# A change to a kernel

A Trainium2 kernel in raw Bass. Each change is traced through the code before it is run; then its result is given, and at the end why.

## The inputs

From the reference program:

~~~python
kernel_name = 'mk_adaln_d1_jaxref_r4_cf4cc1'
~~~

The reference program's inputs, by name, type and shape:

~~~text
L0_attn_x: float32 [4, 2048, 256]
L0_attn_Wq: float32 [256, 256]
L0_attn_Wk: float32 [256, 256]
L0_attn_Wv: float32 [256, 256]
L0_attn_Wo: float32 [256, 256]
L0_ffn_norm_gamma: float32 [256]
L0_ffn_slot_norm_gamma: float32 [256]
L0_ffn_slot_embeds: float32 [8, 128, 256]
L0_ffn_w1: float32 [8, 256, 1024]
L0_ffn_b1: float32 [8, 1024]
L0_ffn_w2: float32 [8, 1024, 256]
L0_ffn_b2: float32 [8, 256]
L0_c: float32 [4, 256]
L0_wmod: float32 [256, 1536]
~~~

## The kernel

This version passes the check below. Parts that the changes do not touch are left out, as marked.

~~~python
import concourse.bass as bass
from concourse import mybir
from contextlib import ExitStack
import numpy as np
B, T, D = 4, 2048, 256
H, HD = 16, 16
P = 128
NT = T // P
NC = 4
CH = T // NC
KD = D // P
E, S, HID = 8, 128, 1024
M = E * S
JH = HID // P
PARTS = 3
Q_PART = [0, 0, 1, 1, 0, 2]
K_PART = [0, 1, 0, 1, 2, 0]
SLOTS = len(Q_PART)
KROWS = SLOTS * HD
BROWS = KROWS + PARTS
MU = 36
NMX = 3
NST = 3
LN_EPS = 1e-5
NEG = -1e30
LOWEST = -3e38
SCALE = HD ** -0.5
CHUNK_OF_QUAD = [0, 1, 1, 2, 2, 2, 3, 3, 3, 3]
FIRST_QUAD = [0, 1, 3, 6]
LAST_QUAD = [0, 2, 5, 9]
SQ = len(CHUNK_OF_QUAD)
UNITS_OF_QUAD = [3 if q in LAST_QUAD else 4 for q in range(SQ)]
FIRST_UNIT = [sum(UNITS_OF_QUAD[:q]) for q in range(SQ)]
SU = sum(UNITS_OF_QUAD)
WEIGH_AFTER = {FIRST_UNIT[q] + 1: q - 1 for q in range(1, SQ)}
EVAC_AFTER = {5: 0, 12: 1, 23: 2}
TURN_AFTER = {2: 3, 8: 0, 15: 1, 26: 2}
ROWS_AFTER = 34
MAXES_AHEAD = 3
MAXES_BY = [min(MU, MAXES_AHEAD + (8 * (u + 1)) // 7) for u in range(SU)]
NEGMAX_AFTER = MAXES_BY.index(MU)
DVE_LINKS_B = 73
def max_units():
    for c in range(NC):
        yield c, "diag", 0, 0
        yield c, "odd", 0, 0
        yield c, "even", 0, 0
        for kc in range(c):
            for r in range(4):
                yield c, "full", r, kc
FIRST_MAX_OF_LATER_HALF = [c for c, *_ in max_units()].index(NC // 2)
def adaln_block(nc, x, Wq, Wk, Wv, Wo, norm_gamma, slot_gamma, slot_embeds, w1, b1, w2, b2, cond, wmod,
                rope_cos, rope_sin, ident_in, mask_in, maskT_in, out):
    f32, bf16 = mybir.dt.float32, mybir.dt.bfloat16
    ALU, ACT, AX = mybir.AluOpType, mybir.ActivationFunctionType, mybir.AxisListType
    assert B & (B - 1) == 0
    x1_park = nc.dram_tensor("x1_park", (B, P, NT * D), f32, kind="Internal").ap()
    nc.disable_value_cache = True
    ctx = ExitStack()
    with ctx:
        def sb(name, shape, dt=f32):
            return ctx.enter_context(nc.sbuf_tensor(name, shape, dt))
        def sem(name):
            return ctx.enter_context(nc.semaphore(name))
# ... lines 65 to 73 left out
        identb = sb("identb", [P, P], bf16)
        maskTb = sb("maskTb", [P, P], bf16)
# ... lines 76 to 91 left out
        negp = sb("negp", [P, PARTS, NT], bf16)
        nrow = sb("nrow", [PARTS * NT, 3, P], bf16)
        rden = sb("rden", [P, NT])
        negc = sb("negc", [P, NT])
        negM = sb("negM", [P, E])
        dsum = sb("dsum", [P, E])
        maxM = sb("maxM", [P, E, NC])
        dsum2 = sb("dsum2", [P, E, 2])
        rcd = sb("rcd", [P, 2])
        diag = sb("diag", [P, 4, P])
        R1 = sb("R1", [P, 16384])
        R2 = sb("R2", [P, 16896])
        R3 = sb("R3", [P, 4112])
        R4 = sb("R4", [P, 4096])
        def view(r, a, n, dt=f32):
            v = r[:, a:a + n]
            return v if dt == f32 else v.bitcast(dt)
        QS = view(R1, 0, 6144, bf16).rearrange("p (s f t) -> p s f t", s=PARTS, f=2)
        KS = view(R1, 6144, 6144, bf16).rearrange("p (s f t) -> p s f t", s=PARTS, f=2)
        qst = [view(R1, 12288, 1024, bf16), view(R1, 13312, 1024, bf16), view(R2, 0, 1024, bf16)]
        kst = [view(R1, 14336, 1024, bf16), view(R1, 15360, 1024, bf16), view(R2, 1024, 1024, bf16)]
        Eb = [view(R2, 2048 + 512 * i, 512) for i in range(8)]
        outT = [view(R2, 6144 + 512 * i, 512) for i in range(2)]
        vh = [view(R2, 7168 + 512 * i, 512).rearrange("p (t c) -> p t c", c=32) for i in range(3)]
        vall = view(R2, 8704, 4096).rearrange("p (t d) -> p t d", d=D)
        cosT = [view(R2, a, 512) for a in (16384, 12800, 13312, 13824)]
        sinT = [view(R2, 14336 + CH * c, 512) for c in range(NC)]
        xres = view(R2, 12800, 4096).rearrange("p (t d) -> p t d", d=D)
        rope_ab = [view(R2, 4096 * i, 2048).rearrange("p (n t) -> p n t", t=CH) for i in range(2)]
        rope_r = [view(R2, 2048 + 4096 * i, 1024).rearrange("p (f t) -> p f t", f=2) for i in range(2)]
        rope_r2 = [view(R2, 3072 + 4096 * i, 1024).rearrange("p (f t) -> p f t", f=2) for i in range(2)]
        hT = view(R3, 0, 4096).rearrange("p (k t) -> p k t", k=KD)
        xh = view(R1, 12288, 4096).rearrange("p (t d) -> p t d", d=D)
        otok = view(R4, 0, 4096).rearrange("p (t d) -> p t d", d=D)
        OT = hT
        osum = view(R3, 0, NT * (HD + 1)).rearrange("p (t i) -> p t i", i=HD + 1)
        xn = otok
        xnT = hT
        L = view(R1, 0, 16384).rearrange("p (n m) -> p n m", m=M)
        EcT = view(R2, 0, 16384).rearrange("p (e t) -> p e t", e=E)
        unused = view(R2, 16384, 512, bf16)
        negcb = view(R3, 0, 2048)
        negMb = view(R3, 2048, 1024)
        rdb = view(R3, 3072, 1024)
        slotsT = view(R3, 0, 2048).rearrange("p (k m) -> p k m", k=KD)
        eo = view(R3, 2048, E * (D + 1)).rearrange("p (e d) -> p e d", e=E)
        gate_next, gate_sign, gate_mag = (view(R3, D * i, D) for i in range(3))
        NR = 3
        w1s = [view(R1, 4096 * i, 2048).rearrange("p (k h) -> p k h", k=KD) for i in range(NR)]
        w2s = [view(R1, 4096 * i + 2048, 2048).rearrange("p (j d) -> p j d", j=JH) for i in range(NR)]
        b2b = view(R1, 12288, 2048).rearrange("p (e d) -> p e d", e=E)
        hTe = [view(R1, 14336 + 1024 * i, 1024).rearrange("p (j s) -> p j s", j=JH) for i in range(2)]
        x1 = otok
        ps = ctx.enter_context(nc.psum_tensor("ps", [P, 8, 512], f32))
        s_w = sem("weights_loaded")
        s_const = sem("constants_made")
        s_pt = sem("prologue_pe_done")
        s_pe_ = sem("prologue_evacuated")
        s_x = [sem(f"x_loaded{c}") for c in range(NC)]
        s_cs = [sem(f"rope_tables_loaded{c}") for c in range(NC)]
        s_silu = sem("silu_of_batch_ready")
        s_modp = sem("modulation_in_psum")
        s_mod = sem("modulation_ready")
        s_xh = sem("xhat_ready")
        s_tp = sem("transposed_in_psum")
        s_te = sem("transposed_evacuated")
        s_qk = sem("qk_in_psum")
        s_rab = sem("rope_products_ready")
        s_rr = sem("roped_ready")
        s_p0 = sem("first_part_ready")
        s_r2 = sem("first_rest_ready")
        s_p1 = sem("second_part_ready")
        s_p2 = sem("third_part_ready_q")
        s_p2k = sem("third_part_ready_k")
        s_ldf = sem("first_stack_half_loaded")
        s_v = sem("v_in_psum")
        s_vf = sem("v_evacuated")
        s_kone = sem("head_buffers_preset")
        s_ld = [sem(f"stack_loaded{i}") for i in range(3)]
        s_bias = [sem(f"max_rows_loaded{i}") for i in range(3)]
        s_mx = sem("max_block_in_psum")
        s_mxf = sem("max_block_reduced")
        s_nm = sem("negmax_parts_ready")
        s_nt = sem("negmax_transposed")
        s_nc = sem("negmax_rows_ready")
        s_st = sem("score_pair_in_psum")
        s_ex = sem("exponentials_ready")
        s_pvq = sem("quad_weighted")
        s_ev = sem("chunk_evacuated")
        s_ot = sem("output_transposed")
        s_oc = sem("output_groups_summed")
        s_on = sem("head_output_ready")
        s_vh = sem("head_v_ready")
        s_xr = sem("residual_loaded")
        s_pj = sem("projection_in_psum")
        s_x1 = sem("x1_ready")
        s_h0 = sem("ln2_scaled")
        s_h1 = sem("ln2_modulated")
        s_sq = sem("squares_summed")
        s_xn = sem("xn_ready")
        s_park = sem("x1_parked")
        s_L = sem("logits_in_psum")
        s_Lc = sem("logits_copied")
        s_Lm = sem("logits_maxed")
        s_dg = sem("diagonal_built")
        s_bc = sem("broadcast_in_psum")
        s_be = sem("broadcast_evacuated")
        s_ltc = sem("logitsT_copied")
        s_lt = sem("logitsT_in_psum")
        s_lmx = sem("slot_max_ready")
        s_lsub = sem("combine_logits_shifted")
        s_ld1 = sem("dispatch_sums_ready")
# ... lines 204 to 208 left out
        s_sT = sem("slots_ready")
        s_ew = [sem(f"expert_weights_loaded{i}") for i in range(NR)]
        s_b2 = sem("b2_loaded")
        s_h = sem("hidden_in_psum")
        s_g = sem("gelu_ready")
        s_y = sem("expert_out_in_psum")
        s_eo = sem("expert_out_ready")
        s_cm = sem("combined_in_psum")
        s_o = sem("out_tile_ready")
        s_x1r = sem("x1_reloaded")
        s_turn = sem("batch_may_start")
        s_xfree = sem("x_may_be_loaded")
        s_out = sem("out_stored")
        s_dvb = sem("dve_own_batch")
        s_own_nm = sem("negmax_step")
# ... lines 224 to 231 left out
        def each_head(eng, body):
            body(0, 0, 0)
            with eng.Fori(0, 4) as t:
                for r in (1, 2, 3):
                    body(t * 3 + r, t + r // 3, r % 3)
            for g in (13, 14, 15):
                body(g, g // 3, g % 3)
        s_passed = {id(e): sem(f"passed_{n}") for n, e in enumerate((nc.tensor, nc.vector, nc.gpsimd, nc.sync))}
        def plain(eng):
            eng.sem_inc(s_passed[id(eng)], 1)
        USES = [6, 5, 5]
# ... lines 243 to 252 left out
        def _(sp):
# ... lines 254 to 261 left out
            sp.dma_start(gam16[:, :], norm_gamma.rearrange("(o d) -> o d", o=1).to_broadcast([P, D])).then_inc(s_w, 16)
            sp.dma_start(pb1[0:E * JH, :], b1.rearrange("e (j p) -> (e j) p", p=P)).then_inc(s_w, 16)
            sp.dma_start(pc[0:B, :], cond).then_inc(s_w, 16)
            sp.dma_start(pmask, mask_in).then_inc(s_w, 16)
# ... lines 266 to 268 left out
            def load_x(i):
                xi = x.rearrange("b (t p) d -> b p t d", p=P)[i].rearrange("o p t d -> p (o t) d")
                for c in range(NC):
                    sp.dma_start(xh[:, 4 * c:4 * c + 4, :], xi[:, 4 * c:4 * c + 4, :]).then_inc(s_x[c], 16)
            load_x(slice(0, 1))
            def load_tables(c):
                sp.dma_start(cosT[c], rope_cos[:, c * CH:(c + 1) * CH]).then_inc(s_cs[c], 16)
                sp.dma_start(sinT[c], rope_sin[:, c * CH:(c + 1) * CH]).then_inc(s_cs[c], 16)
            for c in range(NC):
                load_tables(c)
            nc.sync.sem_inc(s_out, 16)
            with nc.sync.Fori(0, B) as b:
                xb = x.rearrange("b (t p) d -> b p t d", p=P)[bass.ds(b, 1)].rearrange("o p t d -> p (o t) d")
                def load_stack(g, par, tokens=slice(0, T), loaded=None):
                    for j in range(SLOTS):
                        for dst, src, part in ((qst, QS, Q_PART[j]), (kst, KS, K_PART[j])):
                            sp.dma_start(dst[par][16 * j:16 * j + 16, tokens], src[8 * g:8 * g + 8, part, :, tokens]
                                         ).then_inc(loaded or s_ld[par], 16)
                def load_bias(par):
                    sp.dma_start(qst[par][KROWS:BROWS, :], nrow[:, par, :]).then_inc(s_bias[par], 16)
                sp.wait_ge(s_p2, b * 4 + 2)
                sp.wait_ge(s_p2k, b * 4 + 2)
# ... lines 291 to 295 left out
                sp.wait_ge(s_nc, b * 16 + 1)
                load_bias(0)
                for g in range(H):
                    if g + 2 < H:
                        if g:
                            sp.wait_ge(s_st, (b * 16 + g) * SU)
                        load_stack(g + 2, (g + 2) % 3)
                    if g + 1 < H:
                        sp.wait_ge(s_nc, b * 16 + g + 2)
                        load_bias((g + 1) % 3)
                    if g == 0:
                        sp.dma_start(xres, xb).then_inc(s_xr, 16)
                for c in range(NC):
                    sp.wait_ge(s_x1, b * 8 + 2 * c + 2)
                    sp.dma_start(x1_park[bass.ds(b, 1), :, 1024 * c:1024 * c + 1024].rearrange("o p d -> (o p) d"),
                                 xres[:, 4 * c:4 * c + 4, :].rearrange("p t d -> p (t d)")).then_inc(s_park, 16)
                def load_expert(e):
                    sp.dma_start(w1s[e % NR], w1[e].rearrange("(k p) h -> p k h", p=P)).then_inc(s_ew[e % NR], 16)
                    sp.dma_start(w2s[e % NR], w2[e].rearrange("(j p) d -> p j d", p=P)).then_inc(s_ew[e % NR], 16)
                for e in range(NR):
                    sp.wait_ge(s_sl, b * 16 + 4 * (e + 1))
                    load_expert(e)
                sp.wait_ge(s_sl, b * 16 + 16)
                sp.dma_start(b2b, b2.rearrange("(o e) d -> o e d", o=1).to_broadcast([P, E, D])).then_inc(s_b2, 16)
                sp.wait_ge(s_park, b * 64 + 64)
                sp.dma_start(R4[:, :], x1_park[bass.ds(b, 1), :, :].rearrange("o p d -> (o p) d")).then_inc(s_x1r, 16)
                for e in range(NR, E):
                    sp.wait_ge(s_y, b * 8 + e - NR + 1)
                    load_expert(e)
                sp.wait_ge(s_xfree, b + 1)
                plain(nc.sync)
                load_x(bass.ds((b + 1) & (B - 1), 1))
                for c in range(NC):
                    sp.wait_ge(s_cm, b * 16 + 4 * c + 4)
                    load_tables(c)
            for c in range(NC):
                sp.wait_ge(s_cs[c], (B + 1) * 32)
            sp.wait_ge(s_out, B * 16 * NC + 16)
            sp.wait_ge(s_park, B * 16 * NC)
        @block.tensor
        def _(pe):
            mm, tr = nc.tensor.matmul, nc.tensor.transpose
            pe.wait_ge(s_w, 16 * 15)
            pe.wait_ge(s_const, 1)
            for w in range(4):
                for k in range(KD):
                    for r in range(2):
                        tr(ps[:, w, (2 * k + r) * P:(2 * k + r + 1) * P], pw[:, w, r, k * P:(k + 1) * P], ident[:, :])
            for k in range(KD):
                tr(ps[:, 4, k * 4:k * 4 + 4], pc[0:B, k * P:(k + 1) * P], ident[0:B, 0:B])
            tr(ps[:, 5, 0:E * JH], pb1[0:E * JH, :], ident[0:E * JH, 0:E * JH]).then_inc(s_pt, 1)
            pe.wait_ge(s_pe_, 1)
            for k in range(KD):
                for e in range(E):
# ... lines 350 to 352 left out
            def modulation(k):
                pe.wait_ge(s_silu, k + 1)
                for n in range(3):
                    for f in range(KD):
                        mm(ps[:, n, :], silubc[:, f, :], wmod_sb[:, f, n * 512:(n + 1) * 512], start=f == 0, stop=f == 1)
                for q in range(4):
                    for f in range(KD):
                        last = mm(ps[:, 3, q:q + 1], wmod_sb[:, f, q * P:(q + 1) * P], silubc[:, f, 0:1],
                                  start=f == 0, stop=f == 1)
                last.then_inc(s_modp, 1)
            modulation(0)
            with nc.tensor.Fori(0, B) as b:
                pe.wait_ge(s_mod, b + 1)
                def transposes(c, src, done):
                    for k in range(KD):
                        pe.wait_ge(s_te, b * 24 + done + 2 * c + k - 1) if c else None
                        for r in range(4):
                            last = tr(ps[:, k, r * P:(r + 1) * P], src[:, 4 * c + r, k * P:(k + 1) * P], ident[:, :])
                        last.then_inc(s_tp, 1)
# ... lines 372 to 387 left out
                def values(i):
                    if i >= 2:
                        pe.wait_ge(s_vf, b * 8 + i - 1)
                    for r in range(2):
                        t = 2 * i + r
                        for k in range(KD):
                            last = mm(ps[:, 6 + i % 2, r * D:(r + 1) * D], hT[:, k, t * P:(t + 1) * P], wvT[:, k, :],
                                      start=k == 0, stop=k == 1)
                    last.then_inc(s_v, 1)
                def max_unit(G, par, u):
                    c, kind, r, kc = list(max_units())[u]
                    bank = NST + u % NMX
                    q, k = qst[par], kst[par]
                    pe.wait_ge(s_mxf, G * MU + (u + 1))
                    def qt(i):
                        return q[0:KROWS, i * P:(i + 1) * P]
                    if kind == "diag":
                        mm(ps[:, bank, :], identb[:, :], maskb[:, :, :].rearrange("p r t -> p (r t)"),
                           start=True, stop=True)
                        for i in range(4):
                            j = 4 * c + i
                            last = mm(ps[:, bank, i * P:(i + 1) * P], qt(j), k[0:KROWS, j * P:(j + 1) * P],
                                      start=False, stop=True, skip_group_check=True)
                    elif kind == "odd":
                        mm(ps[:, bank, 0:P], qt(4 * c + 1), k[0:KROWS, 4 * c * P:(4 * c + 1) * P], start=True, stop=True)
                        last = mm(ps[:, bank, P:4 * P], qt(4 * c + 3), k[0:KROWS, 4 * c * P:(4 * c + 3) * P],
                                  start=True, stop=True)
                    elif kind == "even":
                        last = mm(ps[:, bank, 0:2 * P], qt(4 * c + 2), k[0:KROWS, 4 * c * P:(4 * c + 2) * P],
                                  start=True, stop=True)
                    else:
                        last = mm(ps[:, bank, :], qt(4 * c + r), k[0:KROWS, kc * CH:(kc + 1) * CH], start=True, stop=True)
                    last.then_inc(s_mx, 1)
                def negmax_rows(G, n_ot):
                    pe.wait_ge(s_nm, G + 1)
                    if n_ot is not None:
                        pe.wait_ge(s_oc, n_ot)
                    plain(nc.tensor)
                    tr(ps[0:PARTS * NT, 7, 0:P // 2].bitcast(bf16), negp[:, :, :].rearrange("p s t -> p (s t)"),
                       identb[:, :]).then_inc(s_nt, 1)
                def score_unit(G, first, par, quad, i):
                    c = CHUNK_OF_QUAD[quad]
                    j0 = 4 * (quad - FIRST_QUAD[c])
                    u = FIRST_UNIT[quad] + i
                    if not (first and u < NST):
                        pe.wait_ge(s_ex, G * SU + (u + 1 - NST))
                    bank = ps[:, u % NST, :]
                    def one(j, at, r, on_diagonal=False):
                        i = mm(bank[:, at:at + CH - r * P], kst[par][0:BROWS, j * P:(j + 1) * P],
                               qst[par][0:BROWS, c * CH + r * P:(c + 1) * CH], start=True, stop=True)
                        if on_diagonal:
                            i = mm(bank[:, at:at + P], identb[:, :], maskTb[:, :], start=False, stop=True,
                                   skip_group_check=True)
                        return i
                    if quad != LAST_QUAD[c]:
                        last = one(j0 + i, 0, 0)
                    elif i == 0:
                        last = one(j0, 0, 0, True)
                    elif i == 1:
                        one(j0 + 1, 0, 1, True)
                        last = one(j0 + 3, 384, 3, True)
                    else:
                        last = one(j0 + 2, 0, 2, True)
                    last.then_inc(s_st, 1)
                def weigh(G, first, par, quad):
                    c = CHUNK_OF_QUAD[quad]
                    j0 = 4 * (quad - FIRST_QUAD[c])
                    diagonal = quad == LAST_QUAD[c]
                    if quad == FIRST_QUAD[c] and not (first and c == 0):
                        pe.wait_ge(s_ev, G * 4 + c)
                    if quad == 0:
                        pe.wait_ge(s_vh, G + 1)
                        mm(ps[:, 6, :], zerosb[:, :], maskb[:, :, :].rearrange("p r t -> p (r t)"),
                           start=True, stop=True)
                    pe.wait_ge(s_ex, G * SU + (FIRST_UNIT[quad] + UNITS_OF_QUAD[quad]))
                    e = Eb[4 * (quad % 2):4 * (quad % 2) + 4]
                    for r in range(4):
                        src = (e[0], e[1][:, 0:384], e[2][:, 0:256], e[1][:, 384:512])[r] if diagonal else e[r]
                        col = r * P if diagonal else 0
                        last = mm(ps[32 * r:32 * r + 32, 6, col:512], vh[par][:, j0 + r, :], src,
                                  start=(quad == FIRST_QUAD[c] and c > 0), stop=True, skip_group_check=True)
                    last.then_inc(s_pvq, 1)
                def output_transposes(G, c, Gnow, first_of_batch=False):
                    pe.wait_ge(s_ev, G * 4 + (c + 1))
                    pe.wait_ge(s_nc, Gnow + 1)
                    if not first_of_batch:
                        pe.wait_ge(s_oc, G * 4 + c)
                    for r in range(4):
                        last = tr(ps[:, 7, r * P:(r + 1) * P], outT[c % 2][:, r * P:(r + 1) * P], ident[:, :])
                    last.then_inc(s_ot, 1)
                for i in range(4):
                    values(i)
                pe.wait_ge(s_rab, b * 8 + 8)
                pe.wait_ge(s_ldf, (b + 1) * 192)
                for u in range(MU):
                    if u == FIRST_MAX_OF_LATER_HALF:
                        pe.wait_ge(s_ld[0], (b * USES[0] + 1) * 192)
                    if u % 8 == 4:
                        values(4 + u // 8)
# ... lines 487 to 489 left out
                def head(g, gq, par):
                    G = b * 16 + g
                    first, last_head = isinstance(g, int) and g == 0, isinstance(g, int) and g == 15
                    nxt, prv = (par + 1) % 3, (par + 2) % 3
                    m = 0
                    if not last_head:
                        ngq = gq + 1 if par == 2 else gq
                        pe.wait_ge(s_ld[nxt], (b * USES[nxt] + ngq + 1) * 192)
                        max_unit(G + 1, nxt, 0)
                        max_unit(G + 1, nxt, 1)
                    if not first:
                        weigh(G - 1, False, prv, SQ - 1)
                    if not last_head:
                        max_unit(G + 1, nxt, 2)
                        m = MAXES_AHEAD
                    pe.wait_ge(s_bias[par], (b * USES[par] + gq + 1) * 16)
                    pe.wait_ge(s_kone, b * 9 + 9)
                    for quad in range(SQ):
                        for i in range(UNITS_OF_QUAD[quad]):
                            u = FIRST_UNIT[quad] + i
                            score_unit(G, first, par, quad, i)
                            while not last_head and m < MAXES_BY[u]:
                                max_unit(G + 1, nxt, m)
                                m += 1
                            if u in WEIGH_AFTER:
                                weigh(G, first, par, WEIGH_AFTER[u])
                            if u in TURN_AFTER:
                                if TURN_AFTER[u] < 3:
                                    output_transposes(G, TURN_AFTER[u], G, first and TURN_AFTER[u] == 0)
                                elif not first:
                                    output_transposes(G - 1, 3, G)
                            if u == ROWS_AFTER and not last_head:
                                negmax_rows(G + 1, G * 4 + 3)
                    if last_head:
                        weigh(G, False, par, SQ - 1)
                        output_transposes(G, 3, G)
                each_head(nc.tensor, head)
                pe.wait_ge(s_on, b * 16 + 16)
                pe.wait_ge(s_ex, (b * 16 + 16) * SU)
                for c in range(NC):
                    transposes(c, otok, 8)
# ... lines 531 to 542 left out
                def turn_xn(c):
                    pe.wait_ge(s_xn, b * 4 + c + 1)
                    for k in range(KD):
                        pe.wait_ge(s_te, b * 24 + 16 + 2 * c + k - (1 if c else k))
                        for r in range(4):
                            last = tr(ps[:, k, r * P:(r + 1) * P], xn[:, 4 * c + r, k * P:(k + 1) * P], ident[:, :])
                        last.then_inc(s_tp, 1)
                def turn_logits(v):
                    c, e = divmod(v, E)
                    pe.wait_ge(s_Lc, b * 16 + 4 * c + 4)
                    if v >= 2:
                        pe.wait_ge(s_ltc, b * 32 + v - 1)
                    for r in range(4):
                        last = tr(ps[:, 2 + v % 2, r * P:(r + 1) * P], L[:, 4 * c + r, e * P:(e + 1) * P], ident[:, :])
                    last.then_inc(s_lt, 1)
# ... lines 558 to 575 left out
                def broadcast(i):
                    pe.wait_ge(s_dg, b * 8 + i + 1)
                    if i >= 2:
                        pe.wait_ge(s_be, b * 8 + i - 1)
                    mm(ps[:, 4 + i % 2, :], ones[:, :], diag[:, :, :].rearrange("p r t -> p (r t)"),
                       start=True, stop=True).then_inc(s_bc, 1)
                pe.wait_ge(s_ltc, b * 32 + 32)
                broadcast(0)
# ... lines 584 to 596 left out
                def hidden(e):
                    pe.wait_ge(s_ew[e % NR], b * 32 * len(range(e % NR, E, NR)) + 32 * (e // NR + 1))
                    if e >= 2:
                        pe.wait_ge(s_g, b * 8 + e - 1)
                    for j in range(JH):
                        for k in range(KD):
                            last = mm(ps[:, 2 * (e % 2) + j // 4, (j % 4) * P:(j % 4 + 1) * P],
                                      w1s[e % NR][:, k, j * P:(j + 1) * P], slotsT[:, k, e * P:(e + 1) * P],
                                      start=k == 0, stop=k == 1)
                    last.then_inc(s_h, 1)
                def expert_out(e):
                    pe.wait_ge(s_g, b * 8 + e + 1)
                    if e >= 2:
                        pe.wait_ge(s_eo, b * 8 + e - 1)
                    for j in range(JH):
                        last = mm(ps[:, 4 + e % 2, 0:D], hTe[e % 2][:, j, :], w2s[e % NR][:, j, :],
                                  start=j == 0, stop=j == JH - 1)
                    last.then_inc(s_y, 1)
                pe.wait_ge(s_be, b * 8 + 8)
                hidden(0)
# ... lines 617 to 631 left out
        def _(act):
            A = nc.scalar.activation
# ... lines 634 to 645 left out
            nc.scalar.copy(siluT[:, :, :].rearrange("p k b -> p (k b)"), ps[:, 4, 0:KD * B])
            nc.scalar.copy(b1T[:, :], ps[:, 5, 0:E * JH]).then_inc(s_pe_, 1)
            act.wait_ge(s_pt, 2)
            for k in range(KD):
                last = nc.scalar.copy(snT[:, k, :], ps[:, 2 * k:2 * k + 2, :].rearrange("p n t -> p (n t)"))
            last.then_inc(s_pe_, 1)
            def deviation(c, before):
                act.wait_ge(s_var, before + c + 1)
                A(rstd[:, 4 * c:4 * c + 4], mv[:, 4 * c:4 * c + 4, 1], ACT.Sqrt, bias=epsc[:, 0:1]).then_inc(s_sd, 1)
            for c in range(NC):
                deviation(c, 0)
            with nc.scalar.Fori(0, B) as b:
                act.wait_ge(s_turn, b + 1)
                def parts_of(i):
                    c, qk = divmod(i, 2)
                    dst = (QS, KS)[qk][:, :, :, c * CH:(c + 1) * CH]
                    act.wait_ge(s_rr, b * 8 + i + 1)
                    nc.scalar.copy(dst[:, 0], rope_r[i % 2]).then_inc(s_p0, 1)
                def parts_of2(i):
                    c, qk = divmod(i, 2)
                    dst = (QS, KS)[qk][:, :, :, c * CH:(c + 1) * CH]
                    act.wait_ge(s_r2, b * 8 + i + 1)
                    nc.scalar.copy(dst[:, 1], rope_r2[i % 2]).then_inc(s_p1, 1)
                def hT_chunk(c):
                    for k in range(KD):
                        act.wait_ge(s_tp, b * 24 + 2 * c + k + 1)
                        A(hT[:, k, c * CH:(c + 1) * CH], ps[:, k, :], ACT.Identity, bias=modcol[:, k:k + 1],
                          scale=modcol[:, 2 + k:3 + k]).then_inc(s_te, 1)
                act.wait_ge(s_mod, b + 1)
                hT_chunk(0)
                hT_chunk(1)
                for i in range(8):
                    parts_of(i)
                    if i:
                        parts_of2(i - 1)
                    if i % 2 == 0 and i < 4:
                        hT_chunk(i // 2 + 2)
                parts_of2(7)
                for i in range(8):
                    act.wait_ge(s_v, b * 8 + i + 1)
                    nc.scalar.copy(vall[:, 2 * i:2 * i + 2, :].rearrange("p t d -> p (t d)"), ps[:, 6 + i % 2, :]).then_inc(s_vf, 1)
                act.wait_ge(s_p2, b * 4 + 4)
                act.wait_ge(s_p2k, b * 4 + 4)
                def evacuate(G, c, early):
                    act.wait_ge(s_pvq, G * SQ + (LAST_QUAD[c] + 1))
                    if not early:
                        act.wait_ge(s_ot, G * 4 + (c - 1))
                    nc.scalar.copy(outT[c % 2], ps[:, 6, :]).then_inc(s_ev, 1)
                def head(g, gq, par):
                    G = b * 16 + g
                    first, last_head = isinstance(g, int) and g == 0, isinstance(g, int) and g == 15
                    if not first:
                        evacuate(G - 1, 3, False)
                    for quad in range(SQ):
                        for i in range(UNITS_OF_QUAD[quad]):
                            u = FIRST_UNIT[quad] + i
                            n = 256 if i == 2 and quad in LAST_QUAD else 512
                            if i == 0 and not (first and quad < 2):
                                act.wait_ge(s_pvq, G * SQ + (quad - 1))
                            act.wait_ge(s_st, G * SU + (u + 1))
                            A(Eb[4 * (quad % 2) + i][:, 0:n], ps[:, u % NST, 0:n], ACT.Exp, scale=SCALE).then_inc(s_ex, 1)
                            if u in EVAC_AFTER:
                                evacuate(G, EVAC_AFTER[u], first and EVAC_AFTER[u] < 2)
                    if last_head:
                        evacuate(G, 3, False)
                each_head(nc.scalar, head)
                for c in range(NC):
                    for k in range(KD):
                        act.wait_ge(s_tp, b * 24 + 8 + 2 * c + k + 1)
                        nc.scalar.copy(OT[:, k, c * CH:(c + 1) * CH], ps[:, k, :]).then_inc(s_te, 1)
                def norms(c):
                    act.wait_ge(s_h1, b * 4 + c + 1)
                    for r in range(4):
                        t = 4 * c + r
                        last = A(R2[:, t * D:(t + 1) * D], xn[:, t, :], ACT.Square,
                                 accum_out=ssq[:, t:t + 1])
                    last.then_inc(s_osq, 1)
                    act.wait_ge(s_osq, b * 4 + c + 1)
                    A(ssq[:, 4 * c:4 * c + 4], ssq[:, 4 * c:4 * c + 4], ACT.Sqrt).then_inc(s_sq, 1)
                def xnT_chunk(c):
                    act.wait_ge(s_pj, b * 8 + 2 * c + 2)
                    for k in range(KD):
                        act.wait_ge(s_tp, b * 24 + 16 + 2 * c + k + 1)
                        nc.scalar.copy(xnT[:, k, c * CH:(c + 1) * CH], ps[:, k, :]).then_inc(s_te, 1)
                def logits_tile(n):
                    act.wait_ge(s_L, b * 16 + n + 1)
                    buf = 4 + 2 * (n % 2)
                    nc.scalar.copy(L[:, n, :], ps[:, buf:buf + 2, :].rearrange("p n t -> p (n t)")).then_inc(s_Lc, 1)
# ... lines 734 to 746 left out
                def turned_logits(v):
                    act.wait_ge(s_lt, b * 32 + v + 1)
                    c, e = divmod(v, E)
                    nc.scalar.copy(EcT[:, e, c * CH:(c + 1) * CH], ps[:, 2 + v % 2, :]).then_inc(s_ltc, 1)
                for n in range(3, NT):
                    logits_tile(n)
                    if n in (6, 10):
                        xnT_chunk(n // 4 + 1)
                    if n == 4:
                        act.wait_ge(s_park, b * 64 + 64)
                    if n >= 4:
                        turned_logits(2 * (n - 4))
# ... lines 759 to 761 left out
                def broadcast(i):
                    act.wait_ge(s_bc, b * 8 + i + 1)
                    if i < 2:
                        dst = negMb[:, i * 512:(i + 1) * 512]
                    elif i < 6:
                        dst = negcb[:, (i - 2) * 512:(i - 1) * 512]
                    else:
                        dst = rdb[:, (i - 6) * 512:(i - 5) * 512]
                    nc.scalar.copy(dst, ps[:, 4 + i % 2, :]).then_inc(s_be, 1)
# ... lines 771 to 792 left out
                def combine_exponential(e):
                    act.wait_ge(s_lsub, b * 8 + e + 1)
                    A(EcT[:, e, :], EcT[:, e, :], ACT.Exp).then_inc(s_ec, 1)
# ... lines 796 to 798 left out
                for e in range(E):
                    act.wait_ge(s_h, b * 8 + e + 1)
                    if e >= 2:
                        act.wait_ge(s_y, b * 8 + e - 1)
                    for j in range(JH):
                        last = A(hTe[e % 2][:, j, :], ps[:, 2 * (e % 2) + j // 4, (j % 4) * P:(j % 4 + 1) * P], ACT.Gelu,
# ... lines 805 to 810 left out
                def store(c):
                    act.wait_ge(s_o, b * 16 + 4 * c + 4)
                    act.dma_start(ob[:, 4 * c:4 * c + 4, :], x1[:, 4 * c:4 * c + 4, :]).then_inc(s_out, 16)
                deviation(0, b * 8 + 8)
                store(0)
# ... lines 816 to 820 left out
                store(3)
        @block.gpsimd
        def _(pool):
            nc.gpsimd.memset(zerosb[:, :], 0.0).then_inc(s_plp, 1)
            nc.gpsimd.memset(ones[:, :], 1.0).then_inc(s_plp, 1)
            with nc.gpsimd.Fori(0, B) as b:
                pool.wait_ge(s_turn, b + 1)
                def third_part_k(c):
                    pool.wait_ge(s_p1, b * 8 + 2 * c + 2)
                    dst = KS[:, :, :, c * CH:(c + 1) * CH]
                    nc.gpsimd.tensor_tensor(out=dst[:, 2], in0=rope_r2[1], in1=dst[:, 1], op=ALU.subtract).then_inc(s_p2k, 1)
                for i in range(8):
                    if i in (3, 5):
                        third_part_k(i // 2 - 1)
                    pool.wait_ge(s_rab, b * 8 + i + 1)
                    if i >= 2:
                        pool.wait_ge(s_r2, b * 8 + i - 1)
                        pool.wait_ge(s_p0, b * 8 + i - 1)
                    ab, r = rope_ab[i % 2], rope_r[i % 2]
                    nc.gpsimd.tensor_tensor(out=r[:, 0, :], in0=ab[:, 0, :], in1=ab[:, 1, :], op=ALU.subtract)
                    nc.gpsimd.tensor_tensor(out=r[:, 1, :], in0=ab[:, 2, :], in1=ab[:, 3, :], op=ALU.add).then_inc(s_rr, 1)
                pool.wait_ge(s_p2, b * 4 + 4)
                pool.wait_ge(s_p2k, b * 4 + 4)
                presets = []
                for i in range(3):
                    presets += [(vh[i][:, :, HD:HD + 1], 1.0), (vh[i][:, :, HD + 1:32], 0.0), (kst[i][KROWS:BROWS, :], 1.0)]
                for n, (dst, value) in enumerate(presets):
                    if n:
                        pool.wait_ge(s_kone, b * 9 + n)
                    plain(nc.gpsimd)
                    nc.gpsimd.memset(dst, value).then_inc(s_kone, 1)
                pool.wait_ge(s_kone, b * 9 + 9)
                pool.wait_ge(s_vf, b * 8 + 8)
                def head_v(G, g, par):
                    plain(nc.gpsimd)
                    nc.gpsimd.tensor_copy(vh[par][:, :, 0:HD], vall[:, :, bass.ds(g * HD, HD)]).then_inc(s_vh, 1)
                head_v(b * 16, 0, 0)
                def head(g, gq, par):
                    G = b * 16 + g
                    last_head = isinstance(g, int) and g == 15
                    if not last_head:
                        if not (isinstance(g, int) and g < 2):
                            pool.wait_ge(s_pvq, (G - 1) * SQ)
                        head_v(G + 1, g + 1, (par + 1) % 3)
                each_head(nc.gpsimd, head)
                for c in range(NC):
                    pool.wait_ge(s_h0, b * 4 + c + 1)
                    v = xn[:, 4 * c:4 * c + 4, :]
                    nc.gpsimd.tensor_tensor(out=v, in0=v, in1=modb[:, 3 * D:4 * D].unsqueeze(1).to_broadcast([P, 4, D]),
                                            op=ALU.add).then_inc(s_h1, 1)
                pool.wait_ge(s_be, b * 8 + 2)
                for n in range(2, NT, 3):
                    nc.gpsimd.tensor_tensor(out=L[:, n, :], in0=L[:, n, :], in1=negMb, op=ALU.add).then_inc(s_edg, 1)
        @block.vector
        def _(dve):
            V = nc.vector
            n_own = {"p": 0, "b": 0}
            def link_p(ins):
                n_own["p"] += 1
                ins.then_inc(s_dvp, 1)
                dve.wait_ge(s_dvp, n_own["p"])
            V.memset(pm[:, :, :], LOWEST)
            V.memset(epsc[:, :], LN_EPS)
            dve.wait_ge(s_w, 16 * 15)
            V.tensor_copy(identb[:, :], ident[:, :])
            V.tensor_copy(maskb[:, :, :].rearrange("p r t -> p (r t)"), pmask)
            V.tensor_copy(maskTb[:, :], pmaskT)
            V.tensor_scalar(gam16[:, :], gam16[:, :], float(D) ** 0.5, None, ALU.mult)
            dve.wait_ge(s_actp, 1)
# ... lines 890 to 906 left out
            V.sem_inc(s_mxf, NMX)
            def silu_columns(k, at):
                for f in range(KD):
                    last = V.tensor_copy(silubc[:, f, :], siluT[:, f, at].to_broadcast([P, P]))
                last.then_inc(s_silu, 1)
            def modulation_out(k, link):
                dve.wait_ge(s_modp, k + 1)
                V.tensor_copy(modb[:, 0:4 * D], ps[:, 0:2, :].rearrange("p n t -> p (n t)"))
                V.tensor_scalar(modb[:, 4 * D:5 * D], ps[:, 2, 0:D], 1.0, None, ALU.add)
                V.tensor_copy(gate_next, ps[:, 2, D:2 * D])
                V.tensor_copy(modcol[:, 0:2], ps[:, 3, 0:2])
                link(V.tensor_scalar(modcol[:, 2:4], ps[:, 3, 2:4], 1.0, None, ALU.add))
            def gate(g, link):
                link(V.tensor_scalar(gate_sign, g, 0.0, 2.0, ALU.is_ge, ALU.mult))
                link(V.scalar_tensor_tensor(out=gate_mag, in0=g, scalar=-1.0, in1=g, op0=ALU.mult, op1=ALU.max))
                link(V.tensor_scalar(gate_mag, gate_mag, 0.25, None, ALU.max))
                link(V.scalar_tensor_tensor(out=g, in0=gate_sign, scalar=-1.0, in1=gate_mag, op0=ALU.add, op1=ALU.mult))
            def gated_projection():
                V.tensor_tensor(out=wogT[:, :, :], in0=woT[:, :, :],
                                in1=modb[:, 2 * D:3 * D].unsqueeze(1).to_broadcast([P, KD, D]),
                                op=ALU.mult).then_inc(s_mod, 1)
            def statistics(src, c, link):
                for r in range(4):
                    t = 4 * c + r
                    last = V.bn_stats(stats[:, t, :], src[:, t, :])
                link(last)
                plain(V)
                for r in range(4):
                    t = 4 * c + r
                    last = V.bn_aggr(mv[:, t, :], stats[:, t, :])
                last.then_inc(s_var, 1)
            def inverse_deviation(c, before, link):
                dve.wait_ge(s_sd, before + c + 1)
                link(V.reciprocal(rstd[:, 4 * c:4 * c + 4], rstd[:, 4 * c:4 * c + 4]))
            def ln1_statistics(c, k, link):
                dve.wait_ge(s_x[c], k * 16 + 16)
                statistics(xh, c, link)
            def ln1_norm(c, k, link):
                inverse_deviation(c, k * 8, link)
                for r in range(4):
                    t = 4 * c + r
                    last = V.tensor_scalar(xh[:, t, :], xh[:, t, :], mv[:, t, 0:1], rstd[:, t:t + 1], ALU.subtract, ALU.mult)
                last.then_inc(s_xh, 1)
# ... lines 950 to 961 left out
            with V.Fori(0, B) as b:
                n_own["b"] = 0
                def link(ins):
                    n_own["b"] += 1
                    ins.then_inc(s_dvb, 1)
                    dve.wait_ge(s_dvb, b * DVE_LINKS_B + n_own["b"])
# ... lines 968 to 981 left out
                def rest1(i):
                    c, qk = divmod(i, 2)
                    dst = (QS, KS)[qk][:, :, :, c * CH:(c + 1) * CH]
                    dve.wait_ge(s_p0, b * 8 + i + 1)
                    if i >= 2:
                        dve.wait_ge((s_p2, s_p2k)[qk], b * 4 + c)
                    V.tensor_tensor(out=rope_r2[i % 2], in0=rope_r[i % 2], in1=dst[:, 0], op=ALU.subtract).then_inc(s_r2, 1)
                def rest2(c, qk=0):
                    dst = (QS, KS)[qk][:, :, :, c * CH:(c + 1) * CH]
                    dve.wait_ge(s_p1, b * 8 + 2 * c + qk + 1)
                    V.tensor_tensor(out=dst[:, 2], in0=rope_r2[qk], in1=dst[:, 1], op=ALU.subtract
                                    ).then_inc((s_p2, s_p2k)[qk], 1)
# ... lines 994 to 1002 left out
                rest2(3, 1)
                dve.wait_ge(s_out, b * 64 + 16)
                units = list(max_units())
                def reduce_unit(G, u):
# ... lines 1007 to 1019 left out
                    last.then_inc(s_mxf, 1)
                def negmax(G, first_of_batch=False):
                    dve.wait_ge(s_mxf, G * MU + (MU + NMX))
                    if not first_of_batch:
                        dve.wait_ge(s_nt, G)
                    V.tensor_reduce(negm[:, :], pm[:, :, :], AX.X, ALU.max, negate=True).then_inc(s_own_nm, 1)
                    dve.wait_ge(s_own_nm, G * 4 + 1)
                    V.tensor_copy(negp[:, 0, :], negm[:, :]).then_inc(s_own_nm, 1)
# ... lines 1028 to 1032 left out
                    V.tensor_tensor(out=negp[:, 2, :], in0=negr[:, :], in1=negp[:, 1, :], op=ALU.subtract).then_inc(s_nm, 1)
                def negrows(G, par):
                    dve.wait_ge(s_nt, G + 1)
                    V.tensor_copy(nrow[:, par, :], ps[0:PARTS * NT, 7, 0:P // 2].bitcast(bf16)).then_inc(s_nc, 1)
                def gather(G, g, c):
                    dve.wait_ge(s_ot, G * 4 + (c + 1))
                    if c == 0 and not (isinstance(g, int) and g == 0):
                        dve.wait_ge(s_on, G)
                    src = ps[:, 7, :].rearrange("p (t q i) -> p t i q", t=4, q=4)[:, :, 0:HD + 1, :]
                    V.tensor_reduce(osum[:, 4 * c:4 * c + 4, :], src, AX.X, ALU.add).then_inc(s_oc, 1)
                    if c == NC - 1:
                        dve.wait_ge(s_oc, G * 4 + 4)
                        V.reciprocal(rden[:, :], osum[:, :, HD]).then_inc(s_own_rd, 1)
                        dve.wait_ge(s_own_rd, G + 1)
                        V.tensor_tensor(out=otok[:, :, bass.ds(g * HD, HD)], in0=osum[:, :, 0:HD],
                                        in1=rden[:, :].unsqueeze(2).to_broadcast([P, NT, HD]), op=ALU.mult).then_inc(s_on, 1)
                for u in range(MU):
                    reduce_unit(b * 16, u)
                negmax(b * 16, True)
                negrows(b * 16, 0)
                def head(g, gq, par):
                    G = b * 16 + g
                    first, last_head = isinstance(g, int) and g == 0, isinstance(g, int) and g == 15
                    m = 0
                    while not last_head and m < MAXES_AHEAD:
                        reduce_unit(G + 1, m)
                        m += 1
                    for u in range(SU):
                        while not last_head and m < MAXES_BY[u]:
                            reduce_unit(G + 1, m)
                            m += 1
                        if u == NEGMAX_AFTER and not last_head:
                            negmax(G + 1)
                        if u in TURN_AFTER:
                            if TURN_AFTER[u] < 3:
                                gather(G, g, TURN_AFTER[u])
                            elif not first:
                                gather(G - 1, g - 1, 3)
                        if u == ROWS_AFTER and not last_head:
                            negrows(G + 1, (par + 1) % 3)
                    if last_head:
                        gather(G, g, 3)
# ... lines 1075 to 1092 left out
                def rms(c):
                    dve.wait_ge(s_sq, b * 4 + c + 1)
                    sl = slice(4 * c, 4 * c + 4)
                    link(V.tensor_scalar(rnorm[:, sl], ssq[:, sl], 1e-12, None, ALU.max))
                    link(V.reciprocal(rnorm[:, sl], rnorm[:, sl]))
                    for r in range(4):
                        t = 4 * c + r
                        last = V.scalar_tensor_tensor(out=xn[:, t, :], in0=xn[:, t, :], scalar=rnorm[:, t:t + 1], in1=gam16[:, :],
                                                      op0=ALU.mult, op1=ALU.mult)
                    last.then_inc(s_xn, 1)
# ... lines 1103 to 1107 left out
                def slot_max(v):
                    c, e = divmod(v, E)
                    dve.wait_ge(s_ltc, b * 32 + v + 1)
                    V.tensor_reduce(maxM[:, e, c:c + 1], EcT[:, e, c * CH:(c + 1) * CH], AX.X, ALU.max).then_inc(s_lmx, 1)
                for n in range(NT):
                    dve.wait_ge(s_Lc, b * 16 + n + 1)
                    V.tensor_reduce(negc[:, n:n + 1], L[:, n, :], AX.X, ALU.max, negate=True).then_inc(s_Lm, 1)
                    if n >= 4:
                        slot_max(2 * (n - 4))
# ... lines 1117 to 1119 left out
                def build_diag(col, i):
                    if i:
                        dve.wait_ge(s_bc, b * 8 + i)
                    V.tensor_tensor(out=diag[:, :, :], in0=ident[:, :].unsqueeze(1).to_broadcast([P, 4, P]),
                                    in1=col.unsqueeze(2).to_broadcast([P, 4, P]), op=ALU.mult).then_inc(s_dg, 1)
                dve.wait_ge(s_lmx, b * 33 + 32)
                V.tensor_reduce(negM[:, :], maxM[:, :, :], AX.X, ALU.max, negate=True).then_inc(s_lmx, 1)
                dve.wait_ge(s_lmx, b * 33 + 33)
                build_diag(negM[:, 0:4], 0)
# ... lines 1129 to 1155 left out
                for e in range(E):
                    dve.wait_ge(s_y, b * 8 + e + 1)
                    V.tensor_tensor(out=eo[:, e, 0:D], in0=ps[:, 4 + e % 2, 0:D], in1=b2b[:, e, :], op=ALU.add).then_inc(s_eo, 1)
                dve.wait_ge(s_eo, b * 8 + 8)
                V.sem_inc(s_xfree, 1)
                dve.wait_ge(s_x1r, b * 16 + 16)
                tmp = [diag[:, 0:2, :].rearrange("p r t -> p (r t)"), diag[:, 2:4, :].rearrange("p r t -> p (r t)")]
                for n in range(NT):
# ... lines 1164 to 1166 left out
                    link(V.scalar_tensor_tensor(out=tmp[n % 2], in0=ps[:, bank, 0:D], scalar=rcd[:, n % 2:n % 2 + 1],
                                                in1=modb[:, 5 * D:6 * D], op0=ALU.mult, op1=ALU.mult))
                    V.tensor_tensor(out=x1[:, n, :], in0=x1[:, n, :], in1=tmp[n % 2], op=ALU.add).then_inc(s_o, 1)
                    if n % 3 == 1 and n // 3 < NC:
                        ln1_statistics(n // 3, b + 1, link)
# ... lines 1172 to 1185 left out
_INS = ["L0_attn_x", "L0_attn_Wq", "L0_attn_Wk", "L0_attn_Wv", "L0_attn_Wo", "L0_ffn_norm_gamma",
        "L0_ffn_slot_norm_gamma", "L0_ffn_slot_embeds", "L0_ffn_w1", "L0_ffn_b1", "L0_ffn_w2", "L0_ffn_b2",
        "L0_c", "L0_wmod"]
def _constants():
    half = HD // 2
    inv_freq = (np.float32(1.0) / np.float32(10000.0) ** (np.arange(half, dtype=np.float32) / np.float32(half))).astype(np.float32)
    ang = (np.arange(T, dtype=np.float32)[None, :] * inv_freq[:, None]).astype(np.float32)
    tri = np.where(np.arange(P)[None, :] <= np.arange(P)[:, None], 0.0, NEG).astype(np.float32)
    ang = np.tile(ang, (H, 1))
    return {"rope_cos": np.cos(ang).astype(np.float32), "rope_sin": np.sin(ang).astype(np.float32),
            "ident": np.eye(P, dtype=np.float32), "mask": np.tile(tri, (1, 4)), "maskT": np.ascontiguousarray(tri.T)}
def kernel(**inputs):
# ... lines 1198 to 1205 left out
    for name, a in given.items():
        arrays[f"in_{name}_dram"] = a
        args.append(nc.dram_tensor(f"in_{name}_dram", a.shape, _mybir.dt.from_np(a.dtype), kind="ExternalInput").ap())
    args.append(nc.dram_tensor("out_0_dram", (B, T, D), _mybir.dt.float32, kind="ExternalOutput").ap())
# ... lines 1210 to 1213 left out
~~~

## The check

Each version is built for the chip and then run in the instruction-level simulator with its race detector on. The run must end, and the outputs must be finite and agree with the reference within bounds. A version can fail by a data race, a semaphore race, a deadlock, NaN or inf, wrong values, a read of memory that it has not written, or a refusal by the build. The simulator fills memory that was never written with NaN and refuses most reads of bytes that still belong to an earlier tile. The race detector takes semaphore waits and drains, with what follows from them, as order. Queue order serves between TensorE's matmuls and transposes, except in the row-tile case below; on another engine it does not order a compute instruction's write after an earlier compute instruction's read, whatever the distance. It also counts as data races, when nothing orders them, two engines on one PSUM bank and 32-partition quadrant, reads included; two matmuls from different row tiles of one tiling mode into one bank and quadrant; and two Pool instructions in which different Q7 cores both read or both write the same 16 partitions, the cores being counted from each operand's start partition. A wait on an engine's compute instruction covers its earlier compute instructions. Most reads of SBUF or PSUM bytes last written under another tensor's name are refused, padding included.

## Change 1, to the kernel above

~~~diff
--- before.py
+++ after.py
@@ -176,6 +176,7 @@
         s_nc = sem("negmax_rows_ready")
         s_st = sem("score_pair_in_psum")
         s_ex = sem("exponentials_ready")
+        s_msk = sem("diagonal_masked")
         s_pvq = sem("quad_weighted")
         s_ev = sem("chunk_evacuated")
         s_ot = sem("output_transposed")
@@ -432,22 +433,18 @@
                     if not (first and u < NST):
                         pe.wait_ge(s_ex, G * SU + (u + 1 - NST))
                     bank = ps[:, u % NST, :]
-                    def one(j, at, r, on_diagonal=False):
-                        i = mm(bank[:, at:at + CH - r * P], kst[par][0:BROWS, j * P:(j + 1) * P],
-                               qst[par][0:BROWS, c * CH + r * P:(c + 1) * CH], start=True, stop=True)
-                        if on_diagonal:
-                            i = mm(bank[:, at:at + P], identb[:, :], maskTb[:, :], start=False, stop=True,
-                                   skip_group_check=True)
-                        return i
+                    def one(j, at, r):
+                        return mm(bank[:, at:at + CH - r * P], kst[par][0:BROWS, j * P:(j + 1) * P],
+                                  qst[par][0:BROWS, c * CH + r * P:(c + 1) * CH], start=True, stop=True)
                     if quad != LAST_QUAD[c]:
                         last = one(j0 + i, 0, 0)
                     elif i == 0:
-                        last = one(j0, 0, 0, True)
+                        last = one(j0, 0, 0)
                     elif i == 1:
-                        one(j0 + 1, 0, 1, True)
-                        last = one(j0 + 3, 384, 3, True)
+                        one(j0 + 1, 0, 1)
+                        last = one(j0 + 3, 384, 3)
                     else:
-                        last = one(j0 + 2, 0, 2, True)
+                        last = one(j0 + 2, 0, 2)
                     last.then_inc(s_st, 1)
                 def weigh(G, first, par, quad):
                     c = CHUNK_OF_QUAD[quad]
@@ -459,7 +456,10 @@
                         pe.wait_ge(s_vh, G + 1)
                         mm(ps[:, 6, :], zerosb[:, :], maskb[:, :, :].rearrange("p r t -> p (r t)"),
                            start=True, stop=True)
-                    pe.wait_ge(s_ex, G * SU + (FIRST_UNIT[quad] + UNITS_OF_QUAD[quad]))
+                    if diagonal:
+                        pe.wait_ge(s_msk, G * 3 * NC + (3 * c + 3))
+                    else:
+                        pe.wait_ge(s_ex, G * SU + (FIRST_UNIT[quad] + UNITS_OF_QUAD[quad]))
                     e = Eb[4 * (quad % 2):4 * (quad % 2) + 4]
                     for r in range(4):
                         src = (e[0], e[1][:, 0:384], e[2][:, 0:256], e[1][:, 384:512])[r] if diagonal else e[r]
@@ -858,10 +858,21 @@
                 def head(g, gq, par):
                     G = b * 16 + g
                     last_head = isinstance(g, int) and g == 15
-                    if not last_head:
-                        if not (isinstance(g, int) and g < 2):
-                            pool.wait_ge(s_pvq, (G - 1) * SQ)
-                        head_v(G + 1, g + 1, (par + 1) % 3)
+                    for c in range(NC):
+                        q = LAST_QUAD[c]
+                        for i in range(3):
+                            pool.wait_ge(s_ex, G * SU + (FIRST_UNIT[q] + i + 1))
+                            e = Eb[4 * (q % 2) + i]
+                            v = e.rearrange("p (n w) -> p n w", n=4)[:, 0:4:3, :] if i == 1 else e[:, 0:P]
+                            n = 2 if i == 1 else 1
+                            plain(nc.gpsimd)
+                            nc.gpsimd.affine_select(out=v, in_=v, pattern=[[0, n], [1, P]] if n > 1 else [[1, P]],
+                                                    compare_op=ALU.is_ge, fill=0.0, base=0,
+                                                    channel_multiplier=-1).then_inc(s_msk, 1)
+                        if c == 0 and not last_head:
+                            if not (isinstance(g, int) and g < 2):
+                                pool.wait_ge(s_pvq, (G - 1) * SQ)
+                            head_v(G + 1, g + 1, (par + 1) % 3)
                 each_head(nc.gpsimd, head)
                 for c in range(NC):
                     pool.wait_ge(s_h0, b * 4 + c + 1)
~~~

### Trace

**Step 1. The hunks.**
- Hunk 1 adds the semaphore `s_msk`.
- Hunk 2, `score_unit`: `one` loses the `identb`/`maskTb` matmul into PSUM banks 0 to 2. It drops no wait.
- Hunk 3, `weigh`: for diagonal quads (0, 2, 5, 9) the wait on `s_ex` becomes `s_msk >= G*12 + 3c+3`. Other quads keep `s_ex`.
- Hunk 4, Pool `head`: adds 12 `affine_select` calls per head on `Eb` (in R2, fp32), each after a wait on `s_ex`. `head_v(G+1)` moves behind the three selects of c = 0.

**Step 2. Which columns need masking?**
Unit 0 of a diagonal quad holds key tile j0 against 512 queries, with its triangle at columns 0:128. Unit 1 holds j0+1 at 0:384 and j0+3 at 384:512, so its triangles are 0:128 and 384:512. Unit 2 holds j0+2 at 0:256, with its triangle at 0:128.

The selects take `e[:, 0:P]` for i = 0 and 2. For i = 1, `n=4` gives w = 128 and `[:, 0:4:3, :]` picks blocks 0 and 3, which are columns 0:128 and 384:512. These match. ACT writes n = 512 columns for i = 0 and 1 and n = 256 for i = 2, so every selected byte was written, under the name R2.

**Step 3. Is the triangle the right way round?**
The partition is the key p and the column is the query f. The predicate is `base + (-1)*p + 1*f >= 0`, so an element stays where f >= p and becomes 0.0 elsewhere. The old `maskT` is `tri.T`, with `tri[q,k]` zero where k <= q, which is the same set. For n = 2, `[[0, 2],[1, 128]]` restarts f in each block, and each block is its own diagonal tile. Key 5, query 4 gives -1 and is filled; key 5, query 5 gives 0 and is kept. The ones column of `vh` then sums the same surviving weights, so the denominator agrees too.

**Step 4. Can exp of an unmasked entry reach inf?**
The row maximum still comes from `max_unit`, whose masks are unchanged, so it covers allowed keys only. A forbidden key can exceed it, giving `exp(0.25*(s-max))` above 1. fp32 overflow needs the exponent near 88, a score gap of about 352. Heads are 16 wide and q and k come from layer-normed x, so gaps of tens are plausible. The weights' scale is not printed, so a small risk remains. A large finite value is replaced before the weighing.

**Step 5. PSUM flags without the mask matmul.**
Each remaining `one` has `start=True, stop=True`. In unit 1 the second starts at column 384 and clears the bank's bits, but no later matmul adds to columns 0:384, so the data stay. TensorE queue order covers the pair. The bank is reused behind `s_ex >= G*36 + (u-2)`, untouched.

**Step 6. The select counts, by hand.**
FIRST_UNIT is 0, 3, 7, 10, 14, 18, 21, 25, 29, 33 and SU = 36.
- G = 0, c = 0: Pool waits for `s_ex` 1, 2, 3 and raises `s_msk` to 1, 2, 3. `weigh` of quad 0 waits for 3.
- c = 1, q = 2: waits 8, 9, 10; `s_msk` 4 to 6; `weigh` waits for 6.
- c = 2, q = 5: waits 19 to 21; `s_msk` 9.
- c = 3, q = 9: waits 34 to 36; `s_msk` 12.
- G = 7: base 84, and c = 1 ends at 90, which is 7*12+6.
- G = 63: 756 + 12 = 768, the final total.

Only Pool increments `s_msk`, and a wait on its instruction covers the earlier ones, so no other increment can satisfy the wait.

**Step 7. Is PE ordered after ACT for columns Pool never touches?**
`e[0][:, 128:512]` is written by ACT alone. The chain is ACT write, `s_ex`, Pool wait, select, `s_msk`, PE wait. Pool's third wait is FIRST_UNIT[q]+3, the same value as the removed wait. The order is kept.

**Step 8. Reuse of `Eb`.**
Quads 0 and 2 share `Eb[0..2]`. ACT starts quad 2 at unit 7 behind `s_pvq >= G*10+1`, which needs `weigh` of quad 0, which needed `s_msk` 3. Pool's selects are therefore finished before ACT overwrites. Pool's next write of `Eb[0]` follows `s_ex` 8, so its write after its own earlier read is ordered through PE and ACT, not by its queue.

Quads 5 and 9 use `Eb[4..6]`. Quad 7 lies between: ACT waits `s_pvq` 6 at unit 25, covering quad 5; quad 9 waits 8 at unit 33. Across heads, quad 0 of G+1 waits `(G+1)*10-1` (quad 8 weighed), and quad 1, on the buffers of quad 9, waits `(G+1)*10`, which covers quad 9 and its selects. This holds in the Fori trips also.

**Step 9. Does moving `head_v` break `vh`?**
`head_v(G+1)` writes `vh[(par+1)%3]`, last read by `weigh` of G-2. The wait `s_pvq >= (G-1)*10` stands directly before it and covers that. `head_v(0)` remains before the loop. `weigh(G+1, quad 0)` waits for `s_vh` G+2, raised after Pool's c = 0 selects of head G.

**Step 10. Can a cycle form?**
For c = 0 of head G, Pool needs `s_ex` G*36+3. Those score units need `s_bias`, `s_kone`, and `s_ex` of earlier units. ACT's unit 0 needs quad 8 of G-1 weighed, not quad 9.

`evacuate(G-1, 3)` comes first on ACT, however. It needs `weigh(G-1, 9)`, hence `s_msk` G*12. Pool reached that using `s_ex` G*36, which ACT issued before the evacuation, and the `s_pvq` (G-2)*10 wait ahead of `head_v(G)`, which quad 9 of G-3 already met. PE issues `weigh(G-1, 9)` after two max units, whose `s_mxf` comes from the vector engine, not Pool.

For quad 0, PE blocks after unit 4 on `s_msk` 3; units 0 to 2 are already issued, and ACT's quad 0 needs nothing from that weighing. Quad 5 blocks after unit 22 with units 18 to 20 issued. In the last head, `weigh(G, 9)` follows unit 35. No loop closes.

**Step 11. Neighbours and legality on Pool.**
Operands are SBUF fp32 starting at partition 0, as are those of `head_v`, so the same Q7 core serves the same 16 partitions; neither touches PSUM. Input equals output exactly within each select. The Trainium skill does not say what forms `affine_select` accepts, but the pattern has two levels matching shape [P, 2, 128], a plain free layout. Each select has a `plain` increment ahead of it; nothing printed waits on that semaphore.

After head 15, R2 is rewritten by ACT `norms`, behind `s_h1`, a later Pool instruction, so selects and `vall` reads are finished.

**Step 12. Leftovers.**
`maskTb` is still written and no longer read by the printed lines, which harms nothing. One semaphore is added to the printed declarations. Part of the end of the kernel is left out and is not guessed at.

**Step 13. Weighing.**
No fault was found. The riskiest new access is Pool's in-place write of `Eb` between ACT and PE. `pe.wait_ge(s_msk, G * 3 * NC + (3 * c + 3))` closes it towards PE, and ACT's `s_pvq` wait closes its reuse. The remaining doubts are overflow of an unmasked exponential and the builder's view of the two-level select. The forecast is that the version passes.

Verdict before the run: it passes the check (chance of passing: 88 in 100).

### Result

The version produced NaN or inf.

~~~text
NonfiniteError: dt.float32@ps_set:[[4096, 128], [1, 512]]_acted has 45 nonfinite elements, 0.06866455078125%
~~~

## Trying a fix

Step 4 named this overflow as a risk. The message's 45 nonfinite elements are 0.0687% of one 128 by 512 activation reading `ps`: the unmasked `ACT.Exp`. The repair here caps exponents at 0, where allowed scores end, before `Exp`; later selects come too late. ScalarE already owns that read.

~~~diff
--- before.py
+++ after.py
@@ -178,4 +178,5 @@
         s_ex = sem("exponentials_ready")
         s_msk = sem("diagonal_masked")
+        s_cap = sem("diagonal_capped")
         s_pvq = sem("quad_weighted")
         s_ev = sem("chunk_evacuated")
@@ -704,5 +705,11 @@
                                 act.wait_ge(s_pvq, G * SQ + (quad - 1))
                             act.wait_ge(s_st, G * SU + (u + 1))
-                            A(Eb[4 * (quad % 2) + i][:, 0:n], ps[:, u % NST, 0:n], ACT.Exp, scale=SCALE).then_inc(s_ex, 1)
+                            e = Eb[4 * (quad % 2) + i][:, 0:n]
+                            if quad in LAST_QUAD:
+                                A(e, ps[:, u % NST, 0:n], ACT.Relu, scale=-SCALE).then_inc(s_cap, 1)
+                                act.wait_ge(s_cap, G * 3 * NC + (3 * LAST_QUAD.index(quad) + i + 1))
+                                A(e, e, ACT.Exp, scale=-1.0).then_inc(s_ex, 1)
+                            else:
+                                A(e, ps[:, u % NST, 0:n], ACT.Exp, scale=SCALE).then_inc(s_ex, 1)
                             if u in EVAC_AFTER:
                                 evacuate(G, EVAC_AFTER[u], first and EVAC_AFTER[u] < 2)
~~~

`Relu` with `scale=-SCALE` gives max(-x/4, 0), so the following `Exp` stays at or below 1, and allowed scores keep their value up to rounding at the row maximum. The wait on `s_cap`, twelve counts a head, orders the in-place `Exp`; `s_ex` still follows the PSUM read. The select on Pool remains the mask. The remaining risk is a fault that the overflow hid, chiefly in the two-level select or on Pool. Chance of passing: 85 in 100.

The patched version passed the check.

The run confirms that capping at 0 before `Exp` removes the overflow and that the two-level select builds and gives values within bounds in the simulator; the patched version was not run on a chip. The patch cures the fault and keeps the mask on Pool. It gives up back-to-back activations in diagonal units: each runs a second activation over all `n` columns, though only the triangles need it, behind a wait on `s_cap`.

## Why change 1 failed

Subtracting a maximum bounds an exponential only where that maximum covers its score. The row maximum comes from `max_unit`, whose `maskb` matmul leaves allowed keys only; query 0 has just key 0. Before the change the `maskTb` matmul put about -1e30 on the forbidden scores ahead of `Exp`, so they gave 0.

The check also counts values on the way. The Trainium skill says exp overflows far on the positive side, so a large finite score is enough. If the select replaces the value outright, PE, which waits for `s_msk`, never reads the inf, and a chip's output would be sound; that was not run.

The trace in hindsight. Step 4 asked the right question and dropped it. It derived the gap of about 352, near the 355 that an exponent of 88.7 gives, then wrote "gaps of tens are plausible" and "A large finite value is replaced before the weighing". Neither the size nor the finiteness was established. Layer norm bounds x, but the modulation scale `modcol[:, 2 + k:3 + k]` and `Wq`, `Wk` stand between x and the scores, and nothing printed bounds them. Under a check that counts inf on the way, a later replacement gives no cover.

Step 13 listed this overflow as a doubt, yet ranked the Pool write of `Eb` as riskiest. The semaphore counts, buffer reuse and cycle arguments of steps 6 to 10 hold, and the patched version passed with those waits unchanged.

To carry over. When a causal mask moves from before Exp to after it, check that the subtracted maximum covers the entries no longer masked, or that a cap or a known bound keeps their exponents in range. If the maximum covers allowed keys only and nothing else bounds the rest, Exp can overflow, and a check on intermediates fails even where the inf is later overwritten.
